# A change to a kernel

A Trainium2 kernel in raw Bass. Each change is traced through the code before it is run; then its result is given, and at the end why.

## The inputs

From the reference program:

~~~python
kernel_name = 'mk_conv_preact_d2_conv_nchw16_35c695'
~~~

The reference program's inputs, by name, type and shape:

~~~text
x: float32 [8, 16, 512, 512]
L0_conv_w_fft_real: float32 [16, 16, 3, 3, 3]
L0_conv_w_fft_imag: float32 [16, 16, 3, 3, 3]
L0_conv_rot_w: float32 [3, 16]
L0_conv_rot_b: float32 [3]
L0_conv_bn_gamma: float32 [3]
L0_conv_bn_beta: float32 [3]
L1_conv_weight: float32 [16, 16, 3, 3]
~~~

## The kernel

This version passes the check below. Parts that the changes do not touch are left out, as marked.

~~~python
import math
from contextlib import ExitStack
import concourse.bass as bass
from concourse import mybir
F32 = mybir.dt.float32
F16 = mybir.dt.float16
BF16 = mybir.dt.bfloat16
I32 = mybir.dt.int32
ALU = mybir.AluOpType
ACT = mybir.ActivationFunctionType
AX = mybir.AxisListType
B, C, H, W = 8, 16, 512, 512
P = 128
# ... lines 14 to 16 left out
PITCH = W // 2 + 1
TROWS = H // 4 + 1
FOUT = TROWS * PITCH
FIN = (TROWS + 1) * PITCH + 1
BANK = 512
CB = 2
CH = CB * BANK
NFULL = FOUT // CH
NCH = NFULL + 1
TAIL = FOUT - NFULL * CH
EDGE = TAIL + PITCH + 2
ROWS_CH = 4
ALL = B * NCH
# ... lines 30 to 36 stand in the diff
NXT = PITCH + 3
# ... lines 38 to 43 stand in the diff
HS = 4.0
VALID = NPIX // 8
# ... lines 46 to 60 stand in the diff
ASLOTS = 8
AROUND = 4
ABLK = ACHUNK // P
AS = 2.0 ** -8
_COLS = [("gm", 128), ("id0", 256), ("id1", 256), ("pmask", 2), ("row0", 1), ("rown", 1)]
_FIRST = [("mask_g", 128), ("fold", 16), ("fold2", 16), ("rep", 128), ("pair", 16), ("id16", 16),
# ... lines 67 to 75 left out
JOBS = []
JOB0, JOB1 = {}, {}
for _g in range(ALL + LAG):
    if _g < ALL:
        JOB0[_g] = len(JOBS)
        JOBS.append((0, _g))
# ... lines 82 to 87 stand in the diff
def conv_program(nc, x_pix, x_tiles, wf, rotw, small, w1band, consts, firsts, out):
    ctx = ExitStack()
    with ctx:
        def sb(name, shape, dt=F32):
            return ctx.enter_context(nc.sbuf_tensor(name, shape, dt))
        def sem(name):
            return ctx.enter_context(nc.semaphore(name))
        big = sb("x1", [P, RCOLS])
        x1 = big[:, :].bitcast(F16).rearrange("p (f n) -> p f n", f=2)
        nat = sb("nat", [P, 2, NX * CH + NXT], F16)
        xin = sb("xin", [P, NX, CH])
        outb = sb("outb", [P, NO, CH])
# ... lines 100 to 108 left out
        gnp = sb("gnp", [P, 6, B])
        act_sum = sb("act_sum", [P, 2, NACT])
# ... lines 111 to 115 left out
        ps = ctx.enter_context(nc.psum_tensor("ps", [P, 8, BANK], F32))
        psf = ps[:, :, :].rearrange("p a b -> p (a b)")
        taps = nc.dram_tensor("taps_scratch", [B, C, 5, 5, C], F32).ap()
        at_ = [0]
        def early(width, parts=P):
            a = at_[0]
            at_[0] = a + width
            return big[0:parts, a:a + width]
        apix = early(ASLOTS * ACHUNK).rearrange("p (s n) -> p s n", s=ASLOTS)
# ... lines 125 to 130 stand in the diff
        zpad = early(400)
        early(at_[0] % 2)
        alo = early(AROUND * ACHUNK // 2).bitcast(BF16).rearrange("p (s k c) -> p s k c", s=AROUND, k=ABLK)
        ahi = early(AROUND * ABLK * (P + 2) // 2).bitcast(F16).rearrange("p (s k c) -> p s k c", s=AROUND, k=ABLK)
        first = early(NFIRST)
        zerof = early(P + 1)
# ... lines 137 to 143 stand in the diff
                a, z = COL[name]
                return cst[0:parts, a:z]
            a, z = FCOL[name]
            return first[0:parts, a:z]
        const_in = sem("const_in")
        late_in = sem("late_in")
        folded = sem("folded")
        a_in = [sem(f"a_in{s}") for s in range(ASLOTS)]
        a_gram = sem("a_gram")
        a_hi = sem("a_hi")
        a_lo = sem("a_lo")
        a_zero = sem("a_zero")
        a_mask = sem("a_mask")
        zpe = sem("zpe")
        zve = sem("zve")
        zac = sem("zac")
        zdma = sem("zdma")
# ... lines 161 to 168 stand in the diff
        lower_done = sem("lower_done")
        pe_done = sem("pe_done")
        summed = sem("summed")
        hi1_ready = sem("hi1_ready")
        lo1_done = sem("lo1_done")
        wrapped = sem("wrapped")
        st_in = sem("st_in")
        st_pe = sem("st_pe")
        st_read = sem("st_read")
        l1_ready = sem("l1_ready")
        seeded = sem("seeded")
        alpha_ready = sem("alpha_ready")
        bias_ready = sem("bias_ready")
        o_done = sem("o_done")
        out_done = [sem(f"out_done{s}") for s in range(NO)]
        dve_step = sem("dve_step")
        pool_step = sem("pool_step")
        passed = sem("passed")
# ... lines 187 to 190 left out
        stat = {name: sm[:, k:k + 1] for k, name in enumerate(
            ("A1", "V1", "fA", "E1", "kp", "d", "u", "spare", "A", "Q", "M", "neg", "v", "half", "seed", "y", "h", "cc",
             "alpha", "S", "SS"))}
# ... lines 194 to 198 left out
        def load_weights(eng, b, groups, signal):
            for half, r in groups:
                g = (half * 2 + r) * 2 * C
                for row, count, m in ((r, 4, 0),) if half == 0 else ((2 + r, 2, 0), (r, 2, 128)):
                    for ci in range(2):
                        at_ = g + ci * C
                        eng.dma_start(w32[at_:at_ + C, m:m + 64 * count].rearrange("c (a m) -> c a m", m=64),
                                      taps[b, :, row:row + count, ci:ci + 4, :].rearrange("c a q o -> c a (q o)")
                                      ).then_inc(signal, 16)
        def reads(n):
            return CH if n < NFULL else TAIL + 1
        def writes(n):
            return CH if n < NFULL else TAIL
        def banks_of(n):
            return (reads(n) + BANK - 1) // BANK
        def psum_of(job, width):
            at_ = (job % SLOTS) * CH
# ... lines 216 to 221 stand in the diff
                with sp.Fori(0, NACH // ASLOTS) as jj:
                    for s in range(ASLOTS):
                        k = b * NACH + jj * ASLOTS + s
                        hold(sp, a_lo, k + 1)
                        sp.dma_start(apix[:, s, :], x_pix[b, :, bass.ds((jj * ASLOTS + s) * ACHUNK, ACHUNK)]
                                     ).then_inc(a_in[s], 16)
            def load_x(g):
                b, n = divmod(g, NCH)
                if g >= NX:
                    sp.wait_ge(lo0_ready, g - NX + 1)
                sp.dma_start(xin[:, g % NX, 0:writes(n)], x_tiles[b, :, n * CH:n * CH + writes(n)]
                             ).then_inc(x_in[g % NX], 16)
            for g in range(NX):
                load_x(g)
            for dst, src in ((cst[:, :], consts), (w132[:, :], w1band)):
                sp.dma_start(dst, src).then_inc(late_in, 16)
            hold(sp, zve, Z_ZPAD)
            sp.dma_start(taps.rearrange("b c p q o -> (b c) (p q o)"), zpad).then_inc(zdma, 16)
            hold(sp, zdma, 16)
# ... lines 241 to 262 stand in the diff
                sp.wait_ge(out_done[s], 16 * ((ALL - s + NO - 1) // NO))
        @block.tensor
        def _(pe):
            pe.sem_inc(a_gram, AROUND)
            pe.wait_ge(a_zero, 1)
            def gram_pair(bb):
                for h in range(2):
                    b = bb * 2 + h
                    accs = [ps[:, 2 * part + h, 0:P + 1] for part in range(2)]
                    pe.wait_ge(a_mask, 4 * b + 4)
                    for acc in accs:
                        nc.tensor.matmul(acc, zerof[:, 0:P], zerof[:, 0:P + 1], start=True, stop=False)
# ... lines 275 to 282 left out
                    for acc in accs:
                        mm = nc.tensor.matmul(acc, zerof[:, 0:P], zerof[:, 0:P + 1], start=False, stop=True)
                    mm.then_inc(zpe, 1)
            def fold(h):
                pe.wait_ge(a_mask, 4 * (4 * h + 4 + 2))
                for f, name in enumerate(("fold", "fold2")):
                    m = nc.tensor.matmul(ps[0:C, 6 + h, 0:512], c(name),
# ... lines 290 to 298 left out
            def mm(out_, lhs, rhs, last=True):
                m = nc.tensor.matmul(out_, lhs, rhs, start=True, stop=True)
                if last:
                    m.then_inc(zpe, 1)
            fold(1)
            for f in range(2):
                m = nc.tensor.matmul(ps[0:C, 4, 0:B], c("fold"), colsum[:, f, :], start=f == 0, stop=f == 1)
# ... lines 306 to 308 left out
            mm(ps[0:C, 4, 16:32], c("pair", C), zc[0:C, 0:16])
            pe.wait_ge(zve, Z_WA)
            for b in range(B):
                mm(ps[0:C, 4, 64 + 3 * b:67 + 3 * b], gram[:, b, :], zc[0:C, 72 + 3 * b:75 + 3 * b], b == B - 1)
            pe.wait_ge(zve, Z_FORMS)
            mm(ps[:, 5, 0:72], c("ones", C), zc[0:C, 96:168], False)
            mm(ps[:, 5, 128:160], c("rep", C), zc[0:C, 320:352])
            pe.wait_ge(zve, Z_T)
            mm(ps[0:9 * B, 6, 0:256], zt, wfs)
            pe.wait_ge(zve, Z_MOST)
            mm(ps[0:C, 7, 0:B], zc[0:9 * B, 352:368], c("image", 9 * B))
            pe.wait_ge(zve, Z_BOUND)
            mm(ps[:, 7, 16:24], c("ones", C), zc[0:C, 368:376])
            def quarter(layer, i, n, job, k, half, kind, q, first, last):
                whl, xhl, dj = PASSES[k]
                rows = slice(64 * half, 64 * half + 64)
                w = min(BANK, reads(n) - q * BANK)
                off = q * BANK + dj + (PITCH if half != kind and kind else 0)
# ... lines 327 to 334 stand in the diff
                while done < w:
                    z = (a + done) % RCOLS
                    part = min(w - done, RCOLS - z)
                    ins = nc.tensor.matmul(ps[64 * kind:64 * kind + 64, bank, done:done + part], lhs,
                                           x1[rows, xhl, z:z + part], start=first and done == 0, stop=last and done + part == w)
                    done += part
                return ins
            def chunk_of(job):
                layer, i = JOBS[job]
                return i % NCH if layer == 0 else l1_chunk(i)
            def ready(job):
                layer, i = JOBS[job]
# ... lines 347 to 352 stand in the diff
                    pe.wait_ge(wrapped, b + 1)
                    pe.wait_ge(l1_ready, b + 1)
                if job >= SLOTS:
                    layer, i = JOBS[job - SLOTS]
                    if layer == 0:
                        pe.wait_ge(lo1_done, i + 1)
                        if i % NCH == NFULL:
                            pe.wait_ge(st_read, i // NCH + 1)
# ... lines 361 to 366 stand in the diff
                for half in range(2):
                    turn, k = divmod(at_ - half * TRAIL, len(PASSES))
                    if not 0 <= turn < len(banks):
                        continue
                    job, q = banks[turn]
                    layer, i = JOBS[job]
                    ends = q == banks_of(chunk_of(job)) - 1
# ... lines 374 to 380 stand in the diff
                                             start=True, stop=True).then_inc(st_pe, 1)
                    if half == 1 and k == 0:
                        pe.wait_ge(lower_done, turn + 1)
                    for kind in range(2):
                        done = quarter(layer, i, chunk_of(job), job, k, half, kind, q, half == 0 and k == 0,
                                       half == 1 and k == len(PASSES) - 1)
                    if k == len(PASSES) - 1 and half == 0:
                        done.then_inc(lower_done, 1)
                    if k == len(PASSES) - 1 and half == 1 and ends:
# ... lines 390 to 395 stand in the diff
                with act.Fori(0, NACH // ASLOTS) as jj:
                    for s in range(ASLOTS):
                        act.wait_ge(a_in[s], 16 * (b * (NACH // ASLOTS) + jj + 1))
                        act.wait_ge(a_gram, b * NACH + jj * ASLOTS + s + 1)
                        nc.scalar.activation(ahi[:, s % AROUND, :, 0:P], apix[:, s, :].rearrange("p (k c) -> p k c", c=P),
                                             ACT.Identity, scale=AS).then_inc(a_hi, 1)
# ... lines 402 to 409 left out
                                 ).then_inc(zac, 1)
            act.wait_ge(zac, 4)
            trig = c("trig", 2 * K3)
            for k in range(2):
                nc.scalar.activation(zc[0:2 * K3, 256 + 8 * k:264 + 8 * k], zc[0:2 * K3, 248:256], ACT.Sin,
                                     bias=trig[:, 2 * k + 1:2 * k + 2], scale=trig[:, 2 * k:2 * k + 1]).then_inc(zac, 1)
# ... lines 416 to 425 stand in the diff
                at_ = x1_slot(g)
                if g == TAPS_SLOT:
                    act.wait_ge(taps_rest, 16 * 3 * (B - 1))
                act.wait_ge(summed, g + 1)
                if by_act(b, n):
                    k = act_chunks(b).index(n)
                    nc.scalar.activation(x1[:, 0, at_:at_ + CH], psum_of(JOB0[g], CH), ACT.Identity,
                                         scale=gnp[:, 5, b:b + 1], accum_out=act_sum[:, 0, k:k + 1])
                    nc.scalar.activation(x1[:, 1, at_:at_ + CH].bitcast(BF16), psum_of(JOB0[g], CH), ACT.Square,
                                         scale=gnp[:, 5, b:b + 1], accum_out=act_sum[:, 1, k:k + 1]
                                         ).then_inc(hi1_ready, 1)
                    return
                nc.scalar.activation(x1[:, 0, at_:at_ + writes(n)], psum_of(JOB0[g], writes(n)), ACT.Identity,
                                     scale=gnp[:, 5, b:b + 1]).then_inc(hi1_ready, 1)
            def finish(h):
                b, n = h // NCH, l1_chunk(h)
                if h % NCH == 0:
                    act.wait_ge(bias_ready, b + 1)
                if h >= NO:
                    act.wait_ge(out_done[h % NO], 16 * (h // NO))
                act.wait_ge(pe_done, JOB1[h] + 1)
                nc.scalar.activation(outb[:, h % NO, 0:writes(n)], psum_of(JOB1[h], writes(n)), ACT.Identity,
                                     bias=bias[:, b % 2:b % 2 + 1], scale=1.0 / (HS * X1S)).then_inc(o_done, 1)
# ... lines 449 to 463 stand in the diff
                    finish(g - LAG)
        @block.gpsimd
        def _(pool):
            G = nc.gpsimd
            steps = [0]
            def link(ins):
                ins.then_inc(pool_step, 1)
                steps[0] += 1
                pool.wait_ge(pool_step, steps[0])
            def meet(views):
                for a, z in views:
                    last = G.tensor_tensor(z, a, z, ALU.add)
                link(last)
                for a, z in views:
                    last = G.tensor_copy(a, z)
                link(last)
            def column_ends(b, lo, hi):
                base = b * NCH * CH
                t = lo
                while t < hi:
                    lap = [(base + t * PITCH + s) // RCOLS for s in (0, PITCH - 1)]
                    z = t + 1
                    while z < hi and [(base + z * PITCH + s) // RCOLS for s in (0, PITCH - 1)] == lap:
                        z += 1
                    a, e = [(base + t * PITCH + s) % RCOLS for s in (0, PITCH - 1)]
                    span = (z - t - 1) * PITCH + 1
                    meet([(x1[:, part, a:a + span:PITCH], x1[:, part, e:e + span:PITCH]) for part in range(2)])
                    t = z
            def row_ends(b):
                base = b * NCH * CH
                done = 0
                while done < PITCH:
                    a, z = ((base + t * PITCH + done) % RCOLS for t in (0, TROWS - 1))
                    w = min(PITCH - done, RCOLS - a, RCOLS - z)
# ... lines 498 to 521 stand in the diff
                at_ = x1_slot(b * NCH + NFULL)
                for part in range(2):
                    last = G.tensor_copy(x1[:, part, at_ + TAIL:at_ + EDGE],
                                         chl[:, part:part + 1].to_broadcast([P, EDGE - TAIL]))
                last.then_inc(wrapped, 1)
        @block.vector
        def _(ve):
            V = nc.vector
            ve.sem_inc(a_lo, ASLOTS)
            ve.sem_inc(a_mask, 8)
            V.memset(zpad, 0.0).then_inc(zve, 1)
            V.memset(ahi[:, :, :, P:P + 1], 1.0)
            V.memset(zerof, 0.0).then_inc(a_zero, 1)
            ve.wait_ge(const_in, 16 * 4)
            def halves_pair(bb):
                for h in range(2):
                    b = bb * 2 + h
                    with ve.Fori(0, NACH // ASLOTS) as jj:
                        for s in range(ASLOTS):
                            ve.wait_ge(a_hi, b * NACH + jj * ASLOTS + s + 1)
                            V.scalar_tensor_tensor(alo[:, s % AROUND, :, :], apix[:, s, :].rearrange("p (k c) -> p k c", c=P),
                                                   AS, ahi[:, s % AROUND, :, 0:P], ALU.mult, ALU.subtract).then_inc(a_lo, 1)
                    ve.wait_ge(zpe, b + 1)
                    for f in range(2):
                        V.tensor_tensor(gmask[:, f, bass.ds(b, 1), :].rearrange("p b q -> p (b q)"), ps[:, 2 * f + h, 0:P],
                                        c("mask_g"), ALU.mult).then_inc(a_mask, 1)
                        V.tensor_scalar(colsum[:, f, bass.ds(b, 1)], ps[:, 2 * f + h, P:P + 1], AS, None, ALU.mult
                                        ).then_inc(a_mask, 1)
            def fold_sums(h):
                ve.wait_ge(folded, h + 1)
                return V.tensor_reduce(gram[:, 4 * h:4 * h + 4, :],
                                       ps[0:C, 6 + h, :].rearrange("p (b k c) -> p b c k", b=4, k=8),
                                       AX.X, ALU.add)
            with ve.Fori(0, B // 2 - 1) as bb:
                halves_pair(bb)
            fold_sums(0).then_inc(zve, 1)
            with ve.Fori(B // 2 - 1, B // 2) as bb:
                halves_pair(bb)
            steps = [0]
            def post(ins):
                ins.then_inc(dve_step, 1)
                steps[0] += 1
                return steps[0]
            def after(step):
# ... lines 566 to 571 stand in the diff
                if n == 0:
                    V.tensor_copy(slot[:, 0:PITCH], mean.to_broadcast([P, PITCH]))
                    lo, rows = PITCH, ROWS_CH - 1
                elif n == NFULL:
                    V.tensor_copy(slot[:, TAIL:EDGE], mean.to_broadcast([P, EDGE - TAIL]))
                    lo, rows = TAIL - PITCH, 1
                else:
                    lo, rows = ROWS_CH * n, ROWS_CH
                V.tensor_copy(slot[:, lo:lo + (rows - 1) * PITCH + 1:PITCH], mean.to_broadcast([P, rows])
                              ).then_inc(pad_done, 1)
# ... lines 582 to 594 stand in the diff
                count[0] += 1
                ins.then_inc(zve, 1)
                return count[0]
            def need(step):
                ve.wait_ge(zve, step)
            def link(ins):
                need(go(ins))
                return count[0]
            pe_steps = [B]
            act_steps = [0]
            def after_pe():
                pe_steps[0] += 1
                ve.wait_ge(zpe, pe_steps[0])
            def after_act(times=1):
                act_steps[0] += times
                ve.wait_ge(zac, act_steps[0])
            def at(k, n):
                assert k == n, (k, n)
            n = go(fold_sums(1))
            ve.wait_ge(folded, 3)
            go(V.tensor_copy(zc[0:C, 0:8], ps[0:C, 4, 0:8]))
            need(n)
            diag = wtmp[0:C, 0:B * C].rearrange("p (b c) -> p b c", b=B)
            link(V.tensor_tensor(diag, gram, c("id16", C).unsqueeze(1).to_broadcast([C, B, C]), ALU.mult))
            at(link(V.tensor_reduce(zc[0:C, 8:16], diag, AX.X, ALU.add)), Z_MOM)
# ... lines 620 to 623 left out
            n = go(V.tensor_copy(gmean, ps[0:C, 4, 16:24]))
            go(V.tensor_scalar(square, ps[0:C, 4, 24:32], GN_EPS, None, ALU.add))
# ... lines 626 to 708 left out
            def lo1(g):
                b, n = divmod(g, NCH)
                at_ = x1_slot(g)
                ve.wait_ge(hi1_ready, g + 1)
                V.scalar_tensor_tensor(x1[:, 1, at_:at_ + writes(n)], psum_of(JOB0[g], writes(n)), gnp[:, 5, b:b + 1],
                                       x1[:, 0, at_:at_ + writes(n)], ALU.mult, ALU.subtract).then_inc(lo1_done, 1)
# ... lines 715 to 717 left out
            def one_column(job, at_, side):
                one = psum_of(job, CH)[:, at_:at_ + 1]
                return post(V.tensor_tensor(one, one, c("pmask")[:, side:side + 1], ALU.mult))
            def mask(g):
                n, job = g % NCH, JOB0[g]
                ve.wait_ge(pe_done, job + 1)
                if n == 0:
                    row = psum_of(job, CH)[:, 0:PITCH]
                    after(post(V.tensor_scalar(row, row, c("row0"), None, ALU.mult)))
                    one_column(job, 0, 1)
                    return by_columns(job, PITCH - 1, ROWS_CH - 1)
                if n == NFULL:
                    row = psum_of(job, CH)[:, TAIL - PITCH:TAIL]
                    after(post(V.tensor_scalar(row, row, c("rown"), None, ALU.mult)))
                    one_column(job, TAIL - 1, 0)
                    return by_columns(job, TAIL - PITCH - 1, 1)
                return by_columns(job, ROWS_CH * n - 1, ROWS_CH)
            def sums(g):
                b, n = divmod(g, NCH)
                if by_act(b, n):
                    ve.sem_inc(summed, 1)
                    return
                acc = psum_of(JOB0[g], CH)
                for k in range((writes(n) + BANK - 1) // BANK):
                    at_ = (TAIL_AT + (n - TAIL0) * CB * 6 if n >= TAIL0 else len(dve_chunks(b, 0, n)) * CB * 6) + 6 * k
                    ins = V.bn_stats(stats[:, at_:at_ + 6], acc[:, k * BANK:min((k + 1) * BANK, writes(n))])
                ins.then_inc(summed, 1)
            def high(dst, src, kind):
                return V.tensor_copy(dst[:, 0, kind].rearrange("p d (a m) -> p a d m", a=2),
                                     src[:, 128 * kind:128 * kind + 128].rearrange("p (a d m) -> p a d m", a=2, d=2))
            def low(dst, src, kind):
                hi, lo = [dst[:, part, kind].rearrange("p d (a m) -> p a d m", a=2) for part in range(2)]
                return V.tensor_tensor(lo, src[:, 128 * kind:128 * kind + 128].rearrange(
# ... lines 751 to 759 stand in the diff
                                                      ALU.mult, ALU.add)))
                elif part == 2:
                    high(wc0[:, b % 2], wtmp, 0)
                    after(post(high(wc0[:, b % 2], wtmp, 1)))
                else:
                    low(wc0[:, b % 2], wtmp, 0)
                    low(wc0[:, b % 2], wtmp, 1).then_inc(w0_ready, 1)
            def part_sums(b, k):
# ... lines 768 to 774 stand in the diff
            def act_part(b):
                some = len(act_chunks(b))
# ... lines 777 to 783 stand in the diff
                after(k1)
                k3 = post(V.tensor_scalar(triple[:, 1:2], stat["S"], bound, 1.0 / (HS * count), ALU.mult, ALU.mult))
                after(k2)
                post(V.tensor_scalar(stat["SS"], stat["SS"], bound, bound, ALU.mult, ALU.mult))
                after(k3)
                k4 = post(V.tensor_scalar(stat["S"], triple[:, 1:2], triple[:, 1:2], -count, ALU.mult, ALU.mult))
                after(k4)
                after(post(V.tensor_scalar(triple[:, 2:3], stat["SS"], 1.0 / (HS * HS), stat["S"], ALU.mult, ALU.add)))
            def moments(b):
                post(V.tensor_scalar(stat["d"], gnp[:, 0, b:b + 1], -X1S, stat["kp"], ALU.mult, ALU.add))
                after(post(V.bn_aggr(sm[:, 0:2], stats[:, PART_AT:])))
                post(V.tensor_scalar(stat["E1"], stat["A1"], stat["A1"], stat["V1"], ALU.mult, ALU.add))
                post(V.tensor_scalar(stat["fA"], stat["A1"], FOUT / VALID, None, ALU.mult))
                k4 = post(V.tensor_scalar(stat["A"], stat["A1"], FOUT / VALID, stat["d"], ALU.mult, ALU.subtract))
                after(k4)
                k5 = post(V.tensor_scalar(stat["u"], stat["fA"], stat["A"], stat["d"], ALU.add, ALU.mult))
                after(k5)
                V.tensor_scalar(stat["Q"], stat["E1"], FOUT / VALID, stat["u"], ALU.mult, ALU.subtract).then_inc(st_in, 1)
            def spread(b):
                got = ps[:, CB * (JOB0[b * NCH + NFULL] % SLOTS) + 1, 0:2]
                ve.wait_ge(st_pe, b + 1)
                after(post(V.tensor_copy(stat["M"], got[:, 0:1])))
                V.tensor_scalar(stat["neg"], stat["M"], stat["M"], got[:, 1:2], ALU.mult, ALU.subtract).then_inc(st_read, 1)
                ve.wait_ge(st_read, b + 1)
                k1 = post(V.tensor_scalar(stat["v"], stat["neg"], -1.0, GN_EPS * X1S * X1S, ALU.mult, ALU.add))
                post(V.tensor_scalar(bias[:, 2 + b % 2:3 + b % 2], stat["M"], 1.0 / X1S, None, ALU.mult))
                after(k1)
                k2 = post(V.tensor_scalar(stat["seed"].bitcast(I32), stat["v"].bitcast(I32), 1, None, ALU.arith_shift_right))
                post(V.tensor_scalar(stat["half"], stat["neg"], 0.5, -0.5 * GN_EPS * X1S * X1S, ALU.mult, ALU.add))
# ... lines 813 to 818 stand in the diff
                high(wc1[:, b % 2], wtmp1, 0)
                after(post(high(wc1[:, b % 2], wtmp1, 1)))
                low(wc1[:, b % 2], wtmp1, 0)
                low(wc1[:, b % 2], wtmp1, 1).then_inc(l1_ready, 1)
            def biased(b):
                h = b * NCH
                ve.wait_ge(pe_done, JOB1[h] + 1)
                V.tensor_scalar(bias[:, b % 2:b % 2 + 1], psum_of(JOB1[h], CH)[:, TAIL:TAIL + 1], -1.0 / (HS * X1S),
                                bias[:, 2 + b % 2:3 + b % 2], ALU.mult, ALU.add).then_inc(bias_ready, 1)
            for g in range(2):
                lo0(g)
            for part in range(4):
# ... lines 831 to 876 stand in the diff
                        part_sums(b, k)
                if n == (TAIL0 + 1 if b == 0 else 5):
                    act_part(b)
                if n == 2:
                    after(post(V.tensor_scalar(id1s[:, :], c("id1"), gnp[:, 4, b:b + 1], None, ALU.mult)))
                if b < B - 1 and 14 <= n < 18:
# ... lines 883 to 898 left out
def constants():
# ... lines 900 to 902 left out
    def put(name, a):
        to, (lo, hi) = (k, COL[name]) if name in COL else (early, FCOL[name])
        a = np.asarray(a, np.float32)
        to[0:a.shape[0], lo:hi] = a.reshape(a.shape[0], hi - lo)
# ... lines 907 to 917 left out
    half, r, ci = p // 64, p // 32 % 2, p // 16 % 2
    id0, id1 = np.zeros((P, 2, 2, 64)), np.zeros((P, 2, 2, 64))
    for kind in range(2):
# ... lines 921 to 939 left out
    turn = np.array([0, -1, 1, 1])[steps]
# ... lines 941 to 949 left out
def lay_out(x, wr, wi, rot_w, rot_b, gamma, beta, w1):
# ... lines 951 to 954 left out
    rows = np.zeros((B, 4, 2, C, TROWS + 1, PITCH), np.float32)
# ... lines 956 to 962 left out
    for half in range(2):
# ... lines 964 to 991 left out
~~~

## The check

Each version is built for the chip and then run in the instruction-level simulator with its race detector on. The run must end, and the outputs must be finite and agree with the reference within bounds. A version can fail by a data race, a semaphore race, a deadlock, NaN or inf, wrong values, a read of memory that it has not written, or a refusal by the build. The simulator fills memory that was never written with NaN and refuses most reads of bytes that still belong to an earlier tile.

## Change 1, to the kernel above

~~~diff
--- before.py
+++ after.py
@@ -30,7 +30,9 @@
 PASSES = [(whl, xhl, dj) for whl, xhl in ((0, 0), (1, 0), (0, 1)) for dj in range(2)]
 NX = 4
 NO = 3
-AHEAD = 4
+NB = 3
+NSEVEN = NX + NB
+TURN = (NCH // NSEVEN + 1) * NSEVEN
 LAG = NCH + 2
 RING = NCH + 4
 RCOLS = RING * CH
@@ -38,6 +40,10 @@
 SLOTS = 4
 TRAIL = 9
 GN_EPS, BN_EPS = 1e-5, 1e-5
+ALONE = (0, B - 1)
+DVE_FIRST = 12
+ENDS = (7, 15, 23, NFULL - 1, NFULL)
+WARM = 7
 YS = 16.0
 WS = 64.0
 X1S = YS * WS
@@ -46,15 +52,17 @@
 TAIL0 = NFULL - 3
 PARTS = [(0, 10), (10, 20), (20, TAIL0)]
 def by_act(b, n):
-    return n < TAIL0 and (n % 3 != 0 if b == 0 else 0 < n < 3)
+    if b == 0:
+        return n < TAIL0 and n % 5 != 0
+    return b > 1 and 0 < n < 3
 def dve_chunks(b, lo, hi):
     return [n for n in range(lo, hi) if not by_act(b, n)]
 def act_chunks(b):
     return [n for n in range(TAIL0) if by_act(b, n)]
-PART_AT = CB * 6 * max(len(dve_chunks(b, 0, TAIL0)) for b in range(2))
+PART_AT = CB * 6 * max(len(dve_chunks(b, 0, TAIL0)) for b in range(3))
 TAIL_AT = PART_AT + 3 * (len(PARTS) + 1)
 STATS = TAIL_AT + CB * 6 * (NFULL - TAIL0) + 6
-NACT = max(len(act_chunks(b)) for b in range(2))
+NACT = max(len(act_chunks(b)) for b in range(3))
 PXP = NPIX // P
 ACHUNK = 2048
 NACH = PXP * C // ACHUNK
@@ -82,6 +90,10 @@
     if _g >= LAG:
         JOB1[_g - LAG] = len(JOBS)
         JOBS.append((1, _g - LAG))
+def ahead(g):
+    if g + NSEVEN < TURN + NX:
+        return g + NSEVEN
+    return g + NX if TURN + NX <= g + NX < ALL else None
 def l1_chunk(h):
     k = h % NCH
     return NFULL if k == 0 else k - 1
@@ -125,6 +137,7 @@
         assert at_[0] + 256 <= NCH * CH // 2
         TAPS_AT = at_[0]
         tapsb = early(256, 9 * B)
+        at_[0] = RCOLS // 2
         gmask = early(2 * B * P).rearrange("p (f b q) -> p f b q", f=2, b=B)
         colsum = early(2 * B).rearrange("p (f b) -> p f b", f=2)
         gram = early(B * C, C).rearrange("p (b c) -> p b c", b=B)
@@ -137,7 +150,7 @@
         wfs = early(256, 2 * K3)
         zt, zu = early(9 * B, 2 * K3), early(9 * B, 2 * K3)
         zc = early(384)
-        assert at_[0] <= RCOLS
+        assert at_[0] <= RCOLS // 2 + NCH * CH // 2
         TAPS_SLOT = TAPS_AT // (CH // 2)
         def c(name, parts=P):
             if name in COL:
@@ -161,8 +174,9 @@
         taps_rest = sem("taps_rest")
         x_in = [sem(f"x_in{s}") for s in range(NX)]
         w_in = sem("w_in")
-        w_soft = sem("w_soft")
         pad_done = sem("pad_done")
+        pool_pad = sem("pool_pad")
+        joined = sem("joined")
         hi0_ready = sem("hi0_ready")
         lo0_ready = sem("lo0_ready")
         w0_ready = sem("w0_ready")
@@ -216,6 +230,17 @@
             return psf[:, at_:at_ + width]
         def x1_slot(g):
             return (g % RING) * CH
+        def nat_at(g):
+            spot = g % NSEVEN if g < TURN else (g - TURN) % NX
+            return (nat, spot * CH) if spot < NX else (x1, (NCH + spot - NX) * CH)
+        def joins(g):
+            return nat_end(g) is not None and NX < g <= TURN
+        def nat_end(g):
+            if 0 < g <= TURN and g % NSEVEN == 0:
+                return (x1, (NCH + NB) * CH)
+            if (g % NSEVEN == NX) if g < TURN else (g >= TURN + NX and (g - TURN) % NX == 0):
+                return (nat, NX * CH)
+            return None
         @block.sync
         def _(sp):
             with sp.Fori(0, B) as b:
@@ -241,22 +266,23 @@
             hold(sp, zve, Z_TAPS)
             taps_out(sp, 0, zdma)
             hold(sp, zdma, 16 * 4)
-            load_weights(sp, 0, ((1, 0),), w_in)
+            load_weights(sp, 0, ((0, 0), (1, 0)), w_in)
+            for g in range(NX, 2 * NX):
+                load_x(g)
             def store(h):
                 b, n = h // NCH, l1_chunk(h)
                 sp.wait_ge(o_done, h + 1)
                 sp.dma_start(out[b, :, n * CH:n * CH + writes(n)], outb[:, h % NO, 0:writes(n)]
                              ).then_inc(out_done[h % NO], 16)
-            for g in range(NX, 2 * NX):
-                load_x(g)
             for g in range(ALL + LAG):
                 b, n = divmod(g, NCH)
                 if g + 2 * NX < ALL:
                     load_x(g + 2 * NX)
-                if n == 8 and b < B - 1:
-                    sp.wait_ge(w0_ready, b + 1)
-                    sp.wait_ge(taps_rest, 16 * 3 * (B - 1))
-                    load_weights(sp, b + 1, ((0, 0), (0, 1), (1, 0), (1, 1)), w_in)
+                if 8 <= n < 12 and b < B - 1:
+                    if n == 8:
+                        sp.wait_ge(w0_ready, b + 1)
+                        sp.wait_ge(taps_rest, 16 * 3 * (B - 1))
+                    load_weights(sp, b + 1, (divmod(n - 8, 2),), w_in)
                 if g >= LAG:
                     store(g - LAG)
             for s in range(NO):
@@ -327,8 +353,9 @@
                 bank = CB * (job % SLOTS) + q
                 lhs = (wc0 if layer == 0 else wc1)[rows, (i // NCH) % 2, whl, kind, dj, :]
                 if layer == 0:
-                    a = (i % NX) * CH + off
-                    return nc.tensor.matmul(ps[64 * kind:64 * kind + 64, bank, 0:w], lhs, nat[rows, xhl, a:a + w],
+                    planes, a = nat_at(i)
+                    a += off
+                    return nc.tensor.matmul(ps[64 * kind:64 * kind + 64, bank, 0:w], lhs, planes[rows, xhl, a:a + w],
                                             start=first, stop=last)
                 a = x1_slot((i // NCH) * NCH + n) + off
                 done = 0
@@ -347,6 +374,8 @@
                 b, k = divmod(i, NCH)
                 if layer == 0:
                     pe.wait_ge(lo0_ready, i + 1 if k == NFULL else i + 2)
+                    if joins(i + 1):
+                        pe.wait_ge(joined, sum(joins(z) for z in range(i + 2)))
                     if k == 0:
                         pe.wait_ge(w0_ready, b + 1)
                 elif k == 0:
@@ -361,6 +390,8 @@
                     else:
                         pe.wait_ge(o_done, i + 1)
             pe.wait_ge(zve, Z_S)
+            for _ in range(WARM):
+                nc.tensor.matmul(ps[:, 6, 0:P + 1], zerof[:, 0:P], zerof[:, 0:P + 1], start=True, stop=True)
             banks = [(job, q) for job in range(len(JOBS)) for q in range(banks_of(chunk_of(job)))]
             means = {JOB0[b * NCH + NFULL] + 3: b for b in range(B)}
             for at_ in range(len(banks) * len(PASSES) + TRAIL):
@@ -374,7 +405,7 @@
                     if half == 0 and k == 0:
                         if q == 0:
                             ready(job)
-                        if ends and job in means:
+                        if job in means and (q == 0 if means[job] == B - 1 else ends):
                             b = means[job]
                             pe.wait_ge(st_in, b + 1)
                             nc.tensor.matmul(ps[:, CB * ((job - 3) % SLOTS) + 1, 0:2], c("gm"), sm[:, 8:10],
@@ -390,6 +421,7 @@
                         done.then_inc(pe_done, 1)
         @block.scalar
         def _(act):
+            act.wait_ge(a_in[0], 16)
             for dst, src in ((first, firsts), (rw[:, :], rotw), (smallp[:, :], small), (wfs, wf)):
                 act.dma_start(dst, src).then_inc(const_in, 16)
             with act.Fori(0, B) as b:
@@ -416,10 +448,15 @@
             def hi0(g):
                 b, n = divmod(g, NCH)
                 w = CH if n < NFULL else EDGE
-                act.wait_ge(pad_done, g + 1)
-                if g >= NX:
-                    act.wait_ge(pe_done, JOB0[g - NX] + 1)
-                nc.scalar.activation(nat[:, 0, (g % NX) * CH:(g % NX) * CH + w], xin[:, g % NX, 0:w], ACT.Identity,
+                if DVE_FIRST <= g < NCH:
+                    act.wait_ge(pool_pad, g + 1 - DVE_FIRST)
+                else:
+                    act.wait_ge(pad_done, g + 1 - (NCH - DVE_FIRST if g >= NCH else 0))
+                last = g - (NSEVEN if g < TURN + NX else NX)
+                if last >= 0:
+                    act.wait_ge(pe_done, JOB0[last] + 1)
+                planes, a = nat_at(g)
+                nc.scalar.activation(planes[:, 0, a:a + w], xin[:, g % NX, 0:w], ACT.Identity,
                                      scale=gnp[:, 1, b:b + 1]).then_inc(hi0_ready, 1)
             def hi1(g):
                 b, n = divmod(g, NCH)
@@ -449,15 +486,17 @@
             for g in range(2):
                 hi0(g)
             act.wait_ge(zdma, 16 * 4)
-            load_weights(act, 0, ((1, 1),), w_in)
+            load_weights(act, 0, ((0, 1), (1, 1)), w_in)
             for g in range(2, NX):
+                hi0(g)
+            for g in range(NX, NSEVEN):
                 hi0(g)
             for g in range(ALL + LAG):
                 early = g < ALL and g >= NCH and by_act(*divmod(g, NCH))
                 if early:
                     hi1(g)
-                if g + NX < ALL:
-                    hi0(g + NX)
+                if ahead(g) is not None:
+                    hi0(ahead(g))
                 if g < ALL and not early:
                     hi1(g)
                 if g >= LAG:
@@ -498,24 +537,48 @@
                     meet([(x1[:, part, a:a + w], x1[:, part, z:z + w]) for part in range(2)])
                     done += w
             pool.wait_ge(zve, Z_TAPS)
-            pool.wait_ge(zdma, 16 * 4)
-            load_weights(pool, 0, ((0, 0), (0, 1)), w_soft)
             for b in range(1, B):
                 taps_out(pool, b, taps_rest)
+            def first_pad(g):
+                mean = gnp[:, 0, 0:1]
+                slot = xin[:, g % NX, :]
+                pool.wait_ge(x_in[g % NX], 16 * (g // NX + 1))
+                lo, rows = ROWS_CH * g, ROWS_CH
+                if g == NFULL:
+                    G.tensor_copy(slot[:, TAIL:EDGE], mean.to_broadcast([P, EDGE - TAIL]))
+                    lo, rows = TAIL - PITCH, 1
+                G.tensor_copy(slot[:, lo:lo + (rows - 1) * PITCH + 1:PITCH], mean.to_broadcast([P, rows])
+                              ).then_inc(pool_pad, 1)
+            def join(g):
+                (planes, a), (copy, z) = nat_at(g), nat_end(g)
+                pool.wait_ge(lo0_ready, g + 1)
+                for part in range(2):
+                    last = G.tensor_copy(copy[:, part, z:z + NXT], planes[:, part, a:a + NXT])
+                last.then_inc(joined, 1)
+            def ends(b, n):
+                pool.wait_ge(lo1_done, b * NCH + n + 1)
+                last = max([0] + [m for m in ENDS if m < n])
+                column_ends(b, (last + 1) * CH // PITCH if last else 0, TROWS if n == NFULL else (n + 1) * CH // PITCH)
+            for turn in range(NCH):
+                if DVE_FIRST <= turn + 9 < NCH:
+                    first_pad(turn + 9)
+                if joins(turn + NSEVEN - 1):
+                    join(turn + NSEVEN - 1)
+                if turn - 1 in ENDS:
+                    ends(0, turn - 1)
             for b in range(B):
-                rows = 0
-                for n in (7, 15, 23, NFULL - 1, NFULL):
-                    pool.wait_ge(lo1_done, b * NCH + n + 1)
-                    upto = TROWS if n == NFULL else (n + 1) * CH // PITCH
-                    column_ends(b, rows, upto)
-                    rows = upto
-                pool.wait_ge(seeded, b + 1)
-                for turn in range(3):
-                    link(G.tensor_scalar(stat["h"], stat["y"], stat["half"], stat["y"], ALU.mult, ALU.mult))
-                    link(G.tensor_scalar(stat["y"], stat["h"], 1.5, stat["y"], ALU.add, ALU.mult))
-                G.tensor_scalar(stat["alpha"], stat["y"], X1S, gnp[:, 4, b:b + 1], ALU.mult, ALU.mult
-                                ).then_inc(alpha_ready, 1)
+                for n in ENDS if b else ENDS[-2:]:
+                    ends(b, n)
                 row_ends(b)
+                if b in ALONE:
+                    pool.wait_ge(st_read, b + 1)
+                else:
+                    pool.wait_ge(seeded, b + 1)
+                    for turn in range(3):
+                        link(G.tensor_scalar(stat["h"], stat["y"], stat["half"], stat["y"], ALU.mult, ALU.mult))
+                        link(G.tensor_scalar(stat["y"], stat["h"], 1.5, stat["y"], ALU.add, ALU.mult))
+                    G.tensor_scalar(stat["alpha"], stat["y"], X1S, gnp[:, 4, b:b + 1], ALU.mult, ALU.mult
+                                    ).then_inc(alpha_ready, 1)
                 link(G.tensor_scalar(stat["cc"], stat["d"], stat["M"], gnp[:, 5, b:b + 1], ALU.add, ALU.mult))
                 link(G.tensor_copy(chl[:, 0:1], stat["cc"]))
                 link(G.tensor_tensor(chl[:, 1:2], stat["cc"], chl[:, 0:1], ALU.subtract))
@@ -566,6 +629,8 @@
                 ve.wait_ge(dve_step, step)
             def pad(g):
                 b, n = divmod(g, NCH)
+                if DVE_FIRST <= g < NCH:
+                    return
                 mean = gnp[:, 0, b:b + 1]
                 slot = xin[:, g % NX, :]
                 ve.wait_ge(x_in[g % NX], 16 * (g // NX + 1))
@@ -582,13 +647,16 @@
             def lo0(g):
                 b, n = divmod(g, NCH)
                 w = CH if n < NFULL else EDGE
-                a = (g % NX) * CH
+                planes, a = nat_at(g)
+                end = nat_end(g)
                 ve.wait_ge(hi0_ready, g + 1)
-                ins = V.scalar_tensor_tensor(nat[:, 1, a:a + w], xin[:, g % NX, 0:w], gnp[:, 1, b:b + 1],
-                                             nat[:, 0, a:a + w], ALU.mult, ALU.subtract)
-                if g % NX == 0:
+                ins = V.scalar_tensor_tensor(planes[:, 1, a:a + w], xin[:, g % NX, 0:w], gnp[:, 1, b:b + 1],
+                                             planes[:, 0, a:a + w], ALU.mult, ALU.subtract)
+                if end is not None and not joins(g):
+                    copy, z = end
                     after(post(ins))
-                    ins = V.tensor_copy(nat[:, :, NX * CH:NX * CH + NXT], nat[:, :, 0:NXT])
+                    for part in range(2):
+                        ins = V.tensor_copy(copy[:, part, z:z + NXT], planes[:, part, a:a + NXT])
                 ins.then_inc(lo0_ready, 1)
             count = [2]
             def go(ins):
@@ -751,9 +819,7 @@
                     "p (a d m) -> p a d m", a=2, d=2), hi, ALU.subtract)
             def weights0(b, part):
                 if part == 0:
-                    ve.wait_ge(w_in, 16 * (12 * b + 8))
-                    if b == 0:
-                        ve.wait_ge(w_soft, 16 * 4)
+                    ve.wait_ge(w_in, 16 * 12 * (b + 1))
                     after(post(V.tensor_scalar(wtmp[:, :], w32[:, :], gnp[:, 3, b:b + 1], None, ALU.mult)))
                 elif part == 1:
                     after(post(V.scalar_tensor_tensor(wtmp[:, :], c("id0"), gnp[:, 2, b:b + 1], wtmp[:, :],
@@ -768,7 +834,7 @@
                 chunks = dve_chunks(b, *PARTS[k])
                 a = len(dve_chunks(b, 0, chunks[0])) * CB * 6
                 triple = stats[:, PART_AT + 3 * k:PART_AT + 3 * k + 3]
-                if b < 2:
+                if b < 3:
                     V.memset(triple[:, 0:1], float(CH * len(chunks)))
                 after(post(V.bn_aggr(triple[:, 1:3], stats[:, a:a + CB * 6 * len(chunks)])))
                 after(post(V.tensor_scalar(triple[:, 2:3], triple[:, 2:3], float(CH * len(chunks)), None, ALU.mult)))
@@ -777,7 +843,10 @@
                 count = float(CH * some)
                 triple = stats[:, PART_AT + 3 * len(PARTS):TAIL_AT]
                 bound = gnp[:, 4, b:b + 1]
-                if b < 2:
+                if some == 0:
+                    after(post(V.memset(triple, 0.0)))
+                    return
+                if b < 3:
                     V.memset(triple[:, 0:1], count)
                 k1 = post(V.tensor_reduce(stat["S"], act_sum[:, 0, 0:some], AX.X, ALU.add))
                 k2 = post(V.tensor_reduce(stat["SS"], act_sum[:, 1, 0:some], AX.X, ALU.add))
@@ -813,6 +882,13 @@
                 after(k2)
                 V.tensor_scalar(stat["y"].bitcast(I32), stat["seed"].bitcast(I32), -1.0, float(0x5f3759df), ALU.mult, ALU.add
                                 ).then_inc(seeded, 1)
+            def newton1(b):
+                ve.wait_ge(seeded, b + 1)
+                for turn in range(3):
+                    after(post(V.tensor_scalar(stat["h"], stat["y"], stat["half"], stat["y"], ALU.mult, ALU.mult)))
+                    after(post(V.tensor_scalar(stat["y"], stat["h"], 1.5, stat["y"], ALU.add, ALU.mult)))
+                V.tensor_scalar(stat["alpha"], stat["y"], X1S, gnp[:, 4, b:b + 1], ALU.mult, ALU.mult
+                                ).then_inc(alpha_ready, 1)
             def weights1(b):
                 ve.wait_ge(alpha_ready, b + 1)
                 after(post(V.scalar_tensor_tensor(wtmp1[:, :], w132[:, :], stat["alpha"], id1s[:, :], ALU.mult, ALU.add)))
@@ -831,46 +907,50 @@
                 weights0(0, part)
             for g in range(2, NX):
                 lo0(g)
-            pad(NX)
+            for g in range(NX, NSEVEN):
+                pad(g)
+            for g in range(NX, NSEVEN):
+                lo0(g)
+            pad(NSEVEN)
             for g in range(ALL + LAG):
                 b, n = divmod(g, NCH)
                 if g > LAG and (g - LAG - 1) % NCH == 0:
                     biased((g - LAG - 1) // NCH)
-                if g == ALL:
-                    weights1(B - 1)
                 if g >= ALL:
                     continue
                 masked = mask(g)
                 if n == NFULL:
                     post(V.tensor_copy(stat["kp"], psum_of(JOB0[g], CH)[:, TAIL:TAIL + 1]))
-                elif g + NX + 1 < ALL:
-                    pad(g + NX + 1)
+                if ahead(g + 1) is not None:
+                    pad(ahead(g + 1))
                 after(masked)
                 sums(g)
                 if n == NFULL:
                     ve.wait_ge(summed, g + 1)
                     moments(b)
                     lo1(g)
-                    if g + NX < ALL:
-                        lo0(g + NX)
-                    if g + NX + 1 < ALL:
-                        pad(g + NX + 1)
+                    if ahead(g) is not None:
+                        lo0(ahead(g))
                     spread(b)
+                    if b in ALONE:
+                        newton1(b)
+                        weights1(b)
                 elif b == 0:
                     if n > 0:
                         lo1(g - 1)
-                    lo0(g + NX)
+                    if ahead(g) is not None:
+                        lo0(ahead(g))
                     if n == NFULL - 1:
                         lo1(g)
                 elif by_act(b, n):
-                    if n == 1:
+                    if n == 1 and b > 1:
                         weights1(b - 1)
                     lo1(g)
-                    if g + NX < ALL:
-                        lo0(g + NX)
+                    if ahead(g) is not None:
+                        lo0(ahead(g))
                 else:
-                    if g + NX < ALL:
-                        lo0(g + NX)
+                    if ahead(g) is not None:
+                        lo0(ahead(g))
                     lo1(g)
                 for k, (_, hi) in enumerate(PARTS):
                     if n == hi:
~~~

### Trace

1. Hunks in order.
- Constants: NB=3, NSEVEN=7, TURN=35, ENDS, `by_act`, NACT, `ahead`.
- The early region of `big` is split at RCOLS//2.
- Semaphores: `w_soft` goes; `pool_pad` and `joined` come.
- New helpers `nat_at`, `joins`, `nat_end` place layer-0 input in `nat` and in x1 slots 33 to 36.
- SP: weight groups and load order. PE: `joined` wait, WARM matmuls into bank 6, `means` at q==0.
- ACT: `a_in` wait, `hi0` waits, weight loads, `ahead`.
- Pool: the `zdma` wait and weight load go; `first_pad`, `join`, `ends` come; ALONE batches skip the Newton steps.
- DVE: `pad`, `lo0`, `w_in` count, `act_part`, `newton1`, loop order.

2. Sizes: PITCH=257, FOUT=33153, CH=1024, NFULL=32, NCH=33, TAIL=385, EDGE=644, RCOLS=37888, RING=37. Do the new buffers overlap the early data? x1 slots 33 to 36 are fp32 columns 16896..18943 (plane 0) and 35840..37887 (plane 1). The two asserts stop the early regions at 16896 and at 18944+16896=35840. They are disjoint.

3. `ahead`: g=0..31 gives 7..38, g=32..34 gives None, g=35 gives 39, and so on. With 0..6 in the prologue, every chunk occurs once. `pad` uses `ahead(g+1)` after `pad(NSEVEN)`: 8..38, then 39 at g=34. `pad_done` counts 12 for chunks 0..11, and chunk 33 waits for 33+1-21=13, which is its own increment. `pool_pad` runs 1..21 for chunks 12..32. The counts agree.

4. Can `hi0` overwrite data in use? hi0(14) waits for JOB0[7], the previous user of spot 0. hi0(38) waits for JOB0[31], and hi0(39) for JOB0[35], both in `nat` spots 3 and 0. x1 slot 33 holds chunk 32 until hi1(33), which follows `summed` and so pe_done of job 33. The Trainium skill's TensorE page states that matmuls start and complete in program order, so job 32 has finished reading. This closes.

5. `joins` is true for 7, 11, 14, 18, 21, 25, 28, 32, 35. PE job 6 waits for joined 1, job 31 for 8, job 34 for 9. join(11) rewrites the end of `nat` that job 3 read; it follows lo0(11), which follows hi0(11), which waits for job 4. Closed.

6. `w_in`: group (0,r) issues 2 DMAs and group (1,r) issues 4. SP gives 6 and ACT gives 6, so 16*12 is the full total. Later batches issue 12 over n=8..11, before `weights0` at n=14. No partial count is trusted.

7. Could the new order deadlock? load_x(4) needs lo0(0), issued before `weights0`, and the prologue pads need chunks 4 to 7, loaded after SP's weights. `act.wait_ge(a_in[0], 16)` needs SP's first load, which needs `ve.sem_inc(a_lo, ASLOTS)`, issued before DVE's own const wait. Pool's ends(0,7) at turn 8 needs lo1(7), in DVE trip 8; PE job 8 needs only lo0(9). Trips advance.

8. ALONE batches: `newton1` runs on DVE, and Pool waits for `st_read` before it reads "d" and "M". `weights1` covers batch 0 and 7 there, and 1..6 at n==1 of the following batch. `alpha_ready` increments follow one another through `seeded` and the weights wait. For b=1 `act_part` has some=0 and writes a zero triple, so no sum is read unset. Closed on the printed lines.

9. The removed Pool block took `pool.wait_ge(zdma, 16 * 4)` with it. What did it order? SP issues `sp.dma_start(taps.rearrange("b c p q o -> (b c) (p q o)"), zpad).then_inc(zdma, 16)`, which zeroes all of `taps_scratch` for every batch. SP itself then does `hold(sp, zdma, 16)` before its own `taps_out(sp, 0, zdma)`. Pool now does only `pool.wait_ge(zve, Z_TAPS)` and then `taps_out(pool, b, taps_rest)` for b=1..7, which write into the same DRAM tensor.

10. Does Z_TAPS imply that the zero DMA has landed? Z_TAPS is a count of DVE steps. SP, after issuing the zero DMA, only holds for `zdma` and then for Z_TAPS, so it issues nothing in between that could feed DVE. Only a direct wait on `zdma` by DVE or something ahead of it would help. The printed waits on `zdma` are SP's, and ACT's `act.wait_ge(zdma, 16 * 4)`, which is after the first `hi0` calls. DVE lines 626 to 708 are left out, and none printed waits on it. The DMA page of the Trainium skill says DMAs are not ordered by queue or engine, only by the completion semaphore. So the zero write and the Pool writes to batches 1..7 have no edge between them; a late zero could wipe taps.

11. Pool's column work: turn=32 satisfies `if turn - 1 in ENDS` with 31, so ends(0,31) runs. Then batch 0 takes `ENDS[-2:]` = (31, 32), and ends(0,31) runs again. Its rows are 24*1024//257=95 up to 32*1024//257=127. `meet` is not idempotent: it sets z=a+z, then a=z; a second pass makes both twice the sum. So 32 rows of batch 0 carry doubled edge columns into layer 1. That is finite and wrong, and certain on every schedule.

12. WARM writes bank 6 after Z_S, past the earlier gram steps; zerof is overwritten only by later lo1 calls that follow PE work. first_pad(32) writes 385..643 and column 128, as DVE's `pad` did, after x_in. Nothing found.

13. Two faults stand: the unordered DRAM writes to `taps_scratch`, and the doubled edge columns of batch 0. The race is met during the prologue, long before outputs are compared, and its missing edge does not depend on the timing. The forecast is a data race first; if an unseen wait orders the DRAM writes, the doubled columns would give wrong values instead.

Verdict before the run: it fails with a data race (chance of passing: 6 in 100).

### Result

The version failed with a data race.

~~~text
RaceCondition: Single-core race (core 0)
WRITE(taps_scratch) without proper synchronization with prior op WRITE(taps_scratch) that updates zdma to 16, but this WRITE only waited on zdma >= 0. Both are SDMA packets (numbered per (queue, engine) ring, over the whole run, in the order their producers registered them): prior is packets on HWDGE queue of SP (qSPDynamicHW) engines 0,1,2,3,4,5,6,7,8,9,10,11,12,13,14,15 (#134 on engine 0); current is packets on SWDGE queue 0 (qPoolDynamic) engines 0,1,2 (#0 on engine 0): different DMA queues, and nothing but a waited semaphore orders packets across queues. Remedy: wait the earlier DMA's sema [cut]
Prior Instruction I-184 :  SP DMACopy out=[dt.float32@taps_scratch_set:[[400, 128], [1, 400]]] in=[dt.float32@x1_set+21136:[[37888, 128], [1, 400]]] queue=qSPDynamicHW mode=Copy oob_is_err=True cce_op=AluOpType.bypass single_packet=False ant_dge_precooked=True  update:S[zdma]+=16
Current Instruction I-31793 :  PL DMACopy wait:S[zve]>=47 out=[dt.float32@taps_scratch_set+6496:[[16, 3], [400, 16], [1, 16]]] in=[dt.float32@x1_set+357376:[[37888, 3], [16, 16], [1, 16]]] queue=qPoolDynamic mode=Copy oob_is_err=True cce_op=AluOpType.bypass single_packet=False ant_dge_precooked=False  update:S[taps_rest]+=16
~~~

## Trying a fix

Steps 9 and 10 found it: Prior I-184 is SP's zeroing of `taps_scratch`, which updates zdma to 16; Current I-31793, Pool's, waits only for zve>=47. The deleted zdma wait must return. Step 11's second `ends(0, 31)` would remain, so that repeat goes too.

~~~diff
--- before.py
+++ after.py
@@ -538,4 +538,5 @@
                     done += w
             pool.wait_ge(zve, Z_TAPS)
+            pool.wait_ge(zdma, 16 * 4)
             for b in range(1, B):
                 taps_out(pool, b, taps_rest)
@@ -568,5 +569,5 @@
                     ends(0, turn - 1)
             for b in range(B):
-                for n in ENDS if b else ENDS[-2:]:
+                for n in ENDS if b else ENDS[-1:]:
                     ends(b, n)
                 row_ends(b)
~~~

Pool issues its taps only after the zero DMA and SP's three batch 0 writes have landed; those need nothing from Pool, so no cycle arises. The turns cover ends 7, 15, 23 and 31 of batch 0, and the tail now covers only 32, so each row is summed once. No space total and no cross-engine semaphore total changes. The remaining risk is a further fault in the new input slots, the statistics or left-out lines, which the early race hid. Chance of passing: 73 in 100.

The patched version passed the check.

The pass confirms both edits together; the patched version was not run on a chip. The restored wait is a cure: Pool's writes now follow the landed zeros. "must return" is too strong: a wait at 16 covers the zero fill, and 64 also orders batch 0's writes, which touch other bytes. The three increments of batch 0 cannot stand in for the zero fill's, since SP issues those writes only after its own wait for `zdma` at 16. Removing the repeated `ends(0, 31)` rests on step 11's arithmetic.

## Why change 1 failed

The deciding rule, in the Trainium skill's DMA page, is that the queue or engine does not order DMAs; a waited completion semaphore orders one DMA's write after the write of another DMA on another queue. `zve` counts DVE steps, and it would tell of the zero fill only if a step that it counts had followed a wait on `zdma`; the message, with its "only waited on zdma >= 0", shows that none had. Before the change, Pool's `pool.wait_ge(zdma, 16 * 4)`, written beside its weight loads, protected its writes of batches 1 to 7. A chip is exposed too, since a late zero could erase those taps; that was not run.

The trace in hindsight. The forecast was right, by the real cause, in steps 9 and 10. Step 10 also leaned on DVE lines left out; the message settles that no hidden wait helped.
Step 7, "PE job 8 needs only lo0(9)": false; `ready(8)` also waits for `lo1_done` at 5, for job 4. It is harmless.
Step 12, "overwritten only by later lo1 calls": false as a rule; for `by_act` chunks ACT's Square in `hi1` also writes plane 1, where `zerof` lies.
Step 13, "the doubled columns would give wrong values instead": not shown. The arithmetic of step 11 holds (rows 95 to 126, doubled), but whether the error leaves the bounds was not computed, and the patched version no longer doubles them.

To carry over. When a change deletes a block of DMAs, check whether a wait beside it also ordered the DMAs that remain on that queue, above all against a whole-tensor fill issued from another queue.
